# Expert-phase handshake: the y_done, y_added and gelu semaphores each start from one extra increment, and all their waits are renumbered

A Trainium2 kernel in raw Bass, reviewed for correctness before it was run.

## The reference

~~~python
import numpy as np
import jax
import jax.numpy as jnp
def _softmax(x, axis=-1):
    return jax.nn.softmax(x, axis=axis)
def _gelu(x):
    return jax.nn.gelu(x, approximate=True)
def _silu(x):
    return jax.nn.silu(x)
def _sigmoid(x):
    return jax.nn.sigmoid(x)
def _layernorm(x, axis=-1, eps=1e-05):
    m = jnp.mean(x, axis=axis, keepdims=True)
    v = jnp.var(x, axis=axis, keepdims=True)
    return (x - m) / jnp.sqrt(v + eps)
def _scatter_add(tgt, idx, src, axis=0):
    return tgt.at[idx].add(src)
def _segment_sum(src, seg, n):
    return jax.ops.segment_sum(src, seg, n)
kernel_name = 'mk_vit_tower_d1_tok_img768_r4_faa3a1'
def setup_inputs(seed: int=0):
    np.random.seed(seed)
    _w = jnp.asarray
    def _rec_inputs():
        import jax
        import jax.numpy as jnp
        _rk = jax.random.key(seed)
        x = -1.80045e-05 + 0.999906 * jax.random.normal(jax.random.fold_in(_rk, 1), (64, 3, 96, 96), jnp.float32)
        return x
    x = _rec_inputs()
    def _L0_tok_setup():
        import jax, jax.numpy as jnp
        import numpy as np
        IMAGE_SIZE = 96
        PATCH = 16
        CHANNELS = 3
        TOKEN_DIM = 192
        NUM_PATCHES = (IMAGE_SIZE // PATCH) ** 2
        PATCH_DIM = CHANNELS * PATCH * PATCH
        N_TOKENS = NUM_PATCHES + 1
        def _fixed_pos_embedding(n_tokens, dim):
            i = np.arange(n_tokens, dtype=np.float32)[:, None]
            j = np.arange(dim, dtype=np.float32)[None, :]
            j_even = np.where(j % 2 == 0, j, j - 1)
            angle = i / np.power(10000.0, j_even / dim)
            tab = np.where(j % 2 == 0, np.sin(angle), np.cos(angle)).astype(np.float32)
            return jnp.asarray(tab)
        def _make_patches(image):
            B, C, H, Wd = image.shape
            p = PATCH
            hp, wp = (H // p, Wd // p)
            x = image.reshape(B, C, hp, p, wp, p)
            x = x.transpose(0, 1, 2, 4, 3, 5)
            return x.reshape(B, hp * wp, C * p * p)
        key = jax.random.key(seed)
        k_img, k_w, k_b, k_cls = jax.random.split(key, 4)
        image = jax.random.normal(k_img, (128, CHANNELS, IMAGE_SIZE, IMAGE_SIZE), dtype=jnp.float32)
        W = jax.random.normal(k_w, (TOKEN_DIM, PATCH_DIM), dtype=jnp.float32) / np.sqrt(PATCH_DIM)
        b = jax.random.normal(k_b, (TOKEN_DIM,), dtype=jnp.float32) * 0.01
        class_token = jax.random.normal(k_cls, (1, TOKEN_DIM), dtype=jnp.float32)
        pos_embedding = _fixed_pos_embedding(N_TOKENS, TOKEN_DIM)
        return {'image': image, 'W': W, 'b': b, 'class_token': class_token, 'pos_embedding': pos_embedding}
    _L0_tok_all = _L0_tok_setup()
    _L0_tok_in = {k: v for k, v in _L0_tok_all.items() if k in ('W', 'b', 'class_token', 'pos_embedding')}
    del _L0_tok_all
    def _L0_attn_setup():
        import jax, jax.numpy as jnp
        import numpy as np
        N_HEADS = 12
        HIDDEN = 192
        HEAD_DIM = HIDDEN // N_HEADS
        B, S = (4, 512)
        key = jax.random.key(seed)
        ks = jax.random.split(key, 7)
        bound = 1.0 / np.sqrt(HIDDEN)
        inputs = jax.random.normal(ks[0], (B, S, HIDDEN), dtype=jnp.float32)
        Wq = jax.random.uniform(ks[1], (HIDDEN, HIDDEN), jnp.float32, -bound, bound)
        bq = jax.random.uniform(ks[2], (HIDDEN,), jnp.float32, -bound, bound)
        Wk = jax.random.uniform(ks[3], (HIDDEN, HIDDEN), jnp.float32, -bound, bound)
        bk = jax.random.uniform(ks[4], (HIDDEN,), jnp.float32, -bound, bound)
        Wv = jax.random.uniform(ks[5], (HIDDEN, HIDDEN), jnp.float32, -bound, bound)
        bv = jax.random.uniform(ks[6], (HIDDEN,), jnp.float32, -bound, bound)
        return {'inputs': inputs, 'Wq': Wq, 'bq': bq, 'Wk': Wk, 'bk': bk, 'Wv': Wv, 'bv': bv}
    _L0_attn_all = _L0_attn_setup()
    _L0_attn_in = {k: v for k, v in _L0_attn_all.items() if k in ('Wq', 'bq', 'Wk', 'bk', 'Wv', 'bv')}
    del _L0_attn_all
    def _L0_ffn_setup():
        import jax, jax.numpy as jnp
        import numpy as np
        DIM = 192
        HEADS = 12
        EXPERTS = 8
        HID = 768
        TOP_K = 2
        LN_EPS = 1e-05
        def _layer_norm(x, g, b):
            mu = x.mean(-1, keepdims=True)
            var = ((x - mu) ** 2).mean(-1, keepdims=True)
            return (x - mu) * jax.lax.rsqrt(var + LN_EPS) * g + b
        def _attention(x, qkv_w, qkv_b, proj_w, proj_b):
            B, N, C = x.shape
            hd = C // HEADS
            qkv = (x @ qkv_w + qkv_b).reshape(B, N, 3, HEADS, hd).transpose(2, 0, 3, 1, 4)
            q, k, v = (qkv[0], qkv[1], qkv[2])
            attn = jax.nn.softmax(jnp.einsum('bhnd,bhmd->bhnm', q, k) * hd ** (-0.5), axis=-1)
            o = jnp.einsum('bhnm,bhmd->bhnd', attn, v).transpose(0, 2, 1, 3).reshape(B, N, C)
            return o @ proj_w + proj_b
        def _moe_mlp(xn, gate_w, w1, b1, w2, b2):
            T = xn.shape[0]
            logits = xn @ gate_w
            top_logits, top_idx = jax.lax.top_k(logits, TOP_K)
            top_gates = jax.nn.softmax(top_logits, axis=-1)
            gates = jnp.zeros((T, EXPERTS), xn.dtype).at[jnp.arange(T)[:, None], top_idx].set(top_gates)
            h = jax.nn.gelu(jnp.einsum('td,edh->teh', xn, w1) + b1, approximate=False)
            y = jnp.einsum('teh,ehd->ted', h, w2) + b2
            return jnp.einsum('ted,te->td', y, gates)
        key = jax.random.key(seed)
        ks = jax.random.split(key, 16)
        s = 0.02
        return {'x': jax.random.normal(ks[0], (8, 196, DIM), jnp.float32), 'ln1_g': jnp.ones((DIM,), jnp.float32), 'ln1_b': jnp.zeros((DIM,), jnp.float32), 'qkv_w': jax.random.normal(ks[1], (DIM, 3 * DIM), jnp.float32) * s, 'qkv_b': jnp.zeros((3 * DIM,), jnp.float32), 'proj_w': jax.random.normal(ks[2], (DIM, DIM), jnp.float32) * s, 'proj_b': jnp.zeros((DIM,), jnp.float32), 'ln2_g': jnp.ones((DIM,), jnp.float32), 'ln2_b': jnp.zeros((DIM,), jnp.float32), 'gate_w': jax.random.normal(ks[3], (DIM, EXPERTS), jnp.float32) * s, 'w1': jax.random.normal(ks[4], (EXPERTS, DIM, HID), jnp.float32) * s, 'b1': jnp.zeros((EXPERTS, HID), jnp.float32), 'w2': jax.random.normal(ks[5], (EXPERTS, HID, DIM), jnp.float32) * s, 'b2': jnp.zeros((EXPERTS, DIM), jnp.float32)}
    _L0_ffn_all = _L0_ffn_setup()
    _L0_ffn_in = {k: v for k, v in _L0_ffn_all.items() if k in ('ln1_g', 'ln1_b', 'qkv_w', 'qkv_b', 'proj_w', 'proj_b', 'ln2_g', 'ln2_b', 'gate_w', 'w1', 'b1', 'w2', 'b2')}
    del _L0_ffn_all
    return {'x': x, 'L0_tok_W': _L0_tok_in['W'], 'L0_tok_b': _L0_tok_in['b'], 'L0_tok_class_token': _L0_tok_in['class_token'], 'L0_tok_pos_embedding': _L0_tok_in['pos_embedding'], 'L0_attn_Wq': _L0_attn_in['Wq'], 'L0_attn_bq': _L0_attn_in['bq'], 'L0_attn_Wk': _L0_attn_in['Wk'], 'L0_attn_bk': _L0_attn_in['bk'], 'L0_attn_Wv': _L0_attn_in['Wv'], 'L0_attn_bv': _L0_attn_in['bv'], 'L0_ffn_ln1_g': _L0_ffn_in['ln1_g'], 'L0_ffn_ln1_b': _L0_ffn_in['ln1_b'], 'L0_ffn_qkv_w': _L0_ffn_in['qkv_w'], 'L0_ffn_qkv_b': _L0_ffn_in['qkv_b'], 'L0_ffn_proj_w': _L0_ffn_in['proj_w'], 'L0_ffn_proj_b': _L0_ffn_in['proj_b'], 'L0_ffn_ln2_g': _L0_ffn_in['ln2_g'], 'L0_ffn_ln2_b': _L0_ffn_in['ln2_b'], 'L0_ffn_gate_w': _L0_ffn_in['gate_w'], 'L0_ffn_w1': _L0_ffn_in['w1'], 'L0_ffn_b1': _L0_ffn_in['b1'], 'L0_ffn_w2': _L0_ffn_in['w2'], 'L0_ffn_b2': _L0_ffn_in['b2']}
def reference(x, L0_tok_W, L0_tok_b, L0_tok_class_token, L0_tok_pos_embedding, L0_attn_Wq, L0_attn_bq, L0_attn_Wk, L0_attn_bk, L0_attn_Wv, L0_attn_bv, L0_ffn_ln1_g, L0_ffn_ln1_b, L0_ffn_qkv_w, L0_ffn_qkv_b, L0_ffn_proj_w, L0_ffn_proj_b, L0_ffn_ln2_g, L0_ffn_ln2_b, L0_ffn_gate_w, L0_ffn_w1, L0_ffn_b1, L0_ffn_w2, L0_ffn_b2):
    import jax
    import jax.numpy as jnp
    def _L0_tok_ref(image, W, b, class_token, pos_embedding):
        import jax, jax.numpy as jnp
        import numpy as np
        IMAGE_SIZE = 96
        PATCH = 16
        CHANNELS = 3
        TOKEN_DIM = 192
        NUM_PATCHES = (IMAGE_SIZE // PATCH) ** 2
        PATCH_DIM = CHANNELS * PATCH * PATCH
        N_TOKENS = NUM_PATCHES + 1
        def _fixed_pos_embedding(n_tokens, dim):
            i = np.arange(n_tokens, dtype=np.float32)[:, None]
            j = np.arange(dim, dtype=np.float32)[None, :]
            j_even = np.where(j % 2 == 0, j, j - 1)
            angle = i / np.power(10000.0, j_even / dim)
            tab = np.where(j % 2 == 0, np.sin(angle), np.cos(angle)).astype(np.float32)
            return jnp.asarray(tab)
        def _make_patches(image):
            B, C, H, Wd = image.shape
            p = PATCH
            hp, wp = (H // p, Wd // p)
            x = image.reshape(B, C, hp, p, wp, p)
            x = x.transpose(0, 1, 2, 4, 3, 5)
            return x.reshape(B, hp * wp, C * p * p)
        patches = _make_patches(image)
        tokens = jnp.einsum('bnd,td->bnt', patches, W) + b
        B = tokens.shape[0]
        cls = jnp.broadcast_to(class_token[None, :, :], (B, 1, TOKEN_DIM))
        tokens = jnp.concatenate([cls, tokens], axis=1)
        return tokens + pos_embedding[None, :, :]
    def _L0_attn_ref(inputs, Wq, bq, Wk, bk, Wv, bv):
        import jax, jax.numpy as jnp
        import numpy as np
        N_HEADS = 12
        HIDDEN = 192
        HEAD_DIM = HIDDEN // N_HEADS
        B, S = (4, 512)
        b, s, d = inputs.shape
        h, hd = (N_HEADS, HEAD_DIM)
        def proj(W, bias):
            y = inputs @ W.T + bias
            return y.reshape(b, s, h, hd).transpose(0, 2, 1, 3)
        q = proj(Wq, bq)
        k = proj(Wk, bk)
        v = proj(Wv, bv)
        scale = 1.0 / jnp.sqrt(jnp.asarray(hd, inputs.dtype))
        scores = jnp.einsum('bhqd,bhkd->bhqk', q, k) * scale
        attn = jax.nn.softmax(scores, axis=-1)
        out = jnp.einsum('bhqk,bhkd->bhqd', attn, v)
        return out.transpose(0, 2, 1, 3).reshape(b, s, d)
    def _L0_ffn_ref(x, ln1_g, ln1_b, qkv_w, qkv_b, proj_w, proj_b, ln2_g, ln2_b, gate_w, w1, b1, w2, b2):
        import jax, jax.numpy as jnp
        import numpy as np
        DIM = 192
        HEADS = 12
        EXPERTS = 8
        HID = 768
        TOP_K = 2
        LN_EPS = 1e-05
        def _layer_norm(x, g, b):
            mu = x.mean(-1, keepdims=True)
            var = ((x - mu) ** 2).mean(-1, keepdims=True)
            return (x - mu) * jax.lax.rsqrt(var + LN_EPS) * g + b
        def _attention(x, qkv_w, qkv_b, proj_w, proj_b):
            B, N, C = x.shape
            hd = C // HEADS
            qkv = (x @ qkv_w + qkv_b).reshape(B, N, 3, HEADS, hd).transpose(2, 0, 3, 1, 4)
            q, k, v = (qkv[0], qkv[1], qkv[2])
            attn = jax.nn.softmax(jnp.einsum('bhnd,bhmd->bhnm', q, k) * hd ** (-0.5), axis=-1)
            o = jnp.einsum('bhnm,bhmd->bhnd', attn, v).transpose(0, 2, 1, 3).reshape(B, N, C)
            return o @ proj_w + proj_b
        def _moe_mlp(xn, gate_w, w1, b1, w2, b2):
            T = xn.shape[0]
            logits = xn @ gate_w
            top_logits, top_idx = jax.lax.top_k(logits, TOP_K)
            top_gates = jax.nn.softmax(top_logits, axis=-1)
            gates = jnp.zeros((T, EXPERTS), xn.dtype).at[jnp.arange(T)[:, None], top_idx].set(top_gates)
            h = jax.nn.gelu(jnp.einsum('td,edh->teh', xn, w1) + b1, approximate=False)
            y = jnp.einsum('teh,ehd->ted', h, w2) + b2
            return jnp.einsum('ted,te->td', y, gates)
        B, N, C = x.shape
        x = x + _attention(_layer_norm(x, ln1_g, ln1_b), qkv_w, qkv_b, proj_w, proj_b)
        xn = _layer_norm(x, ln2_g, ln2_b).reshape(B * N, C)
        moe_out = _moe_mlp(xn, gate_w, w1, b1, w2, b2).reshape(B, N, C)
        return x + moe_out
    h = _L0_tok_ref(x, L0_tok_W, L0_tok_b, L0_tok_class_token, L0_tok_pos_embedding)
    h = h + _L0_attn_ref(_layernorm(h, axis=-1), L0_attn_Wq, L0_attn_bq, L0_attn_Wk, L0_attn_bk, L0_attn_Wv, L0_attn_bv)
    h = h + _L0_ffn_ref(_layernorm(h, axis=-1), L0_ffn_ln1_g, L0_ffn_ln1_b, L0_ffn_qkv_w, L0_ffn_qkv_b, L0_ffn_proj_w, L0_ffn_proj_b, L0_ffn_ln2_g, L0_ffn_ln2_b, L0_ffn_gate_w, L0_ffn_w1, L0_ffn_b1, L0_ffn_w2, L0_ffn_b2)
    return h
_drawn_inputs = setup_inputs
def setup_inputs(seed=0):
    import zlib
    import numpy as np
    out = dict(_drawn_inputs(seed))
    spreads = {'L0_ffn_ln1_g': (1.0, 0.6),
     'L0_ffn_ln1_b': (0.0, 0.8),
     'L0_ffn_qkv_b': (0.0, 0.488),
     'L0_ffn_proj_b': (0.0, 0.1),
     'L0_ffn_ln2_g': (1.0, 0.6),
     'L0_ffn_ln2_b': (0.0, 0.667),
     'L0_ffn_b1': (0.0, 0.8),
     'L0_ffn_b2': (0.0, 0.1)}
    factors = {'L0_tok_b': 5.802, 'L0_attn_bq': 25.726, 'L0_attn_bk': 64.0, 'L0_ffn_qkv_w': 3.041}
    for name, (base, spread) in spreads.items():
        noise = np.random.default_rng([zlib.crc32(name.encode()), seed]).standard_normal(out[name].shape)
        drawn = base * np.exp(spread * noise) if base else spread * noise
        out[name] = jnp.asarray(drawn.astype(out[name].dtype))
    for name, factor in factors.items():
        out[name] = (out[name] * factor).astype(out[name].dtype)
    return out
~~~

## The kernel before

This version passed the check below.

~~~python
import numpy as np
import concourse.bass as bass
from concourse import mybir
from contextlib import ExitStack
IMAGES, CHANNELS, SIDE, PATCH = 64, 3, 96, 16
PER_SIDE = SIDE // PATCH
PATCHES = PER_SIDE * PER_SIDE
TOK = PATCHES + 1
DIM, HEADS = 192, 12
HD = DIM // HEADS
EXPERTS, HID = 8, 768
PIX = CHANNELS * PATCH * PATCH
P = 128
TI = 3
TT = TI * TOK
NT = -(-IMAGES // TI)
TAIL = (IMAGES - (NT - 1) * TI) * TOK
GT = 2
NG = NT // GT
KC = PIX // P
D1 = DIM - P
AUG = D1 + 4
SLOT = 32
SH = P // SLOT
MT = HEADS // SH
VW = HD + 1
BIG = float(2 ** 40)
EPS = 1e-5
RSTD_OPS = 8
HC = HID // P
BT = 2
BLK = BT * TT
NB = NT // BT
def inside(t, off):
    return not isinstance(t, int) or 0 <= t + off < NT
def build(nc, x, pos, tok_b, cls, w_emb, wqk_a, wqk_b, wv_a, wv_b, ln1, ln2, proj, gate, w1, b1, w2, b2,
          ident_in, aug_in, iota_in, out):
    f32 = mybir.dt.float32
    u32 = mybir.dt.uint32
    ALU, ACT, AX = mybir.AluOpType, mybir.ActivationFunctionType, mybir.AxisListType.X
    ctx = ExitStack()
    with ctx:
        def sb(name, shape, dt=f32):
            return ctx.enter_context(nc.sbuf_tensor(name, shape, dt))
        def sem(name):
            return ctx.enter_context(nc.semaphore(name))
        ident = sb("ident", [P, P])
        posb = sb("posb", [TT, DIM])
        bias_cls = sb("bias_cls", [TT, DIM])
        wemb = sb("wemb", [P, KC, DIM])
        wqka = sb("wqka", [P, 2, 2 * MT * P])
        wqkb = sb("wqkb", [AUG, 2, 2 * MT * P])
        wva = sb("wva", [P, 2, HEADS * VW])
        wvb = sb("wvb", [AUG, 2, HEADS * VW])
        lnw = sb("lnw", [P, 2, 4])
        projw = sb("projw", [P, 2, DIM])
        gatew = sb("gatew", [P, 2, EXPERTS])
        b2s = sb("b2s", [AUG, 2, DIM])
        iota = sb("iota", [TT, NT, EXPERTS])
        patches = sb("patches", [P, 2, GT, KC, TT])
        h = sb("h", [TT, NT, DIM])
        xall = sb("xall", [TT, NT, DIM])
        oall = sb("oall", [TT, NT, DIM])
        stats = sb("stats", [TT, 4, NT, 2, 3])
        mean = sb("mean", [TT, 4, NT])
        rstd = sb("rstd", [TT, 4, NT])
        gap = sb("gap", [TT, NT])
        half = sb("half", [TT, NT])
        xn = sb("xn", [TT, 2, DIM])
        xt_a = sb("xt_a", [P, 2, TT])
        xt_b = sb("xt_b", [AUG, 2, TT])
        qx = sb("qx", [P, 2, MT, SH, TT])
        kt = sb("kt", [P, 2, MT, TT])
        vt = sb("vt", [TT, 2, HEADS, VW])
        mx = sb("mx", [TT, MT, P])
        pt = sb("pt", [TT, HEADS, TT])
        rs = sb("rs", [TT, HEADS])
        onorm = sb("onorm", [TT, DIM])
        xnt_a = sb("xnt_a", [P, NT * TT])
        xnt_b = sb("xnt_b", [AUG, NT * TT])
        logits = sb("logits", [TT, NT, EXPERTS])
        first = sb("first", [TT, NT, EXPERTS])
        second = sb("second", [TT, NT, EXPERTS])
        gm = sb("gm", [TT, 4, NT])
        gates = sb("gates", [TT, NT, EXPERTS])
        w1s = sb("w1s", [P, 2, 2, HID])
        w2s = sb("w2s", [P, 2, HC, DIM])
        ht = sb("ht", [P, 1, HC, BLK])
        res = h
        bank = [ctx.enter_context(nc.psum_tensor(f"bank{i}", [P, 512], f32)) for i in range(5)]
        s_ps = ctx.enter_context(nc.psum_tensor("s_ps", [P, 3, 512], f32))
        allbanks = [b[:, :] for b in bank] + [s_ps[:, i, :] for i in range(3)]
        v_ps, q_ps, k_ps, o_ps, m_ps = bank
        consts = sem("consts")
        wemb_in, wqkv_in, late_in = sem("wemb_in"), sem("wqkv_in"), sem("late_in")
        x_in = [sem("x_in0"), sem("x_in1")]
        zeroed, posb_a, posb_ready = sem("zeroed"), sem("posb_a"), sem("posb_ready")
        half_set = sem("half_set")
        em_done, ea_done = sem("em_done"), sem("ea_done")
        block = ctx.enter_context(nc.Block())
        L = [dict((n, sem(f"{n}_{l}")) for n in (
            "stat", "rstd", "xn", "t_done", "xt", "q_done", "k_done", "v_done", "q_ready", "k_ready",
            "v_ready", "s_done", "max", "mt_done", "m_ready", "st_done", "exp", "av", "rec", "nrm", "norm"))
            for l in range(2)]
        x0, xstat, xrstd = sem("x0"), sem("xstat"), sem("xrstd")
        ot_done, ot_ready, pj_done, x2, x2stat, x2rstd, resd = (
            sem(n) for n in ("ot_done", "ot_ready", "pj_done", "x2", "x2stat", "x2rstd", "resd"))
        nn, nt_done, nt_ready, g_done, logits_in, gchain, gdiff, gexp = (
            sem(n) for n in ("nn", "nt_done", "nt_ready", "g_done", "logits_in", "gchain", "gdiff", "gexp"))
        w_in = [sem("w_in0"), sem("w_in1")]
        h_done, gelu, y_done, y_added, stored = (sem(n) for n in ("h_done", "gelu", "y_done", "y_added", "stored"))
        CONSTS = 16 * (1 + 2 * TI + 4)
        @block.sync
        def _(sp):
            def load_group(g, p):
                sp.dma_start(patches[:, p].rearrange("p g c t -> p (g c t)"),
                             x[bass.ds(g, 1), :, :].rearrange("a p n -> (a p) n")).then_inc(x_in[p], 16)
            load_group(0, 0)
            sp.dma_start(ident[:, :], ident_in).then_inc(consts, 16)
            sp.dma_start(wemb[:, :, :], w_emb.rearrange("(c p) d -> p c d", p=P)).then_inc(wemb_in, 16)
            load_group(1, 1)
            for i in range(TI):
                sp.dma_start(posb[i * TOK:(i + 1) * TOK, :], pos).then_inc(consts, 16)
            sp.dma_start(bias_cls[:, :], tok_b).then_inc(posb_a, 16)
            sp.wait_ge(posb_a, 16)
            for i in range(TI):
                sp.dma_start(bias_cls[i * TOK:i * TOK + 1, :], cls).then_inc(consts, 16)
            for i in range(2):
                sp.dma_start(xt_b[D1:AUG, i, :], aug_in[:, 0:TT]).then_inc(consts, 16)
            sp.dma_start(xnt_b[D1:AUG, :], aug_in).then_inc(consts, 16)
            sp.dma_start(iota[:, :, :], iota_in).then_inc(consts, 16)
            sp.dma_start(wqka[:, :, :], wqk_a.rearrange("l p n -> p l n")).then_inc(wqkv_in, 16)
            sp.dma_start(wqkb[:, :, :], wqk_b.rearrange("l p n -> p l n")).then_inc(wqkv_in, 16)
            sp.dma_start(wva[:, :, :], wv_a.rearrange("l p n -> p l n")).then_inc(wqkv_in, 16)
            sp.dma_start(wvb[:, :, :], wv_b.rearrange("l p n -> p l n")).then_inc(wqkv_in, 16)
            sp.dma_start(lnw[:, 0, :], ln1).then_inc(late_in, 16)
            sp.dma_start(lnw[:, 1, :], ln2).then_inc(late_in, 16)
            sp.dma_start(projw[:, 0, :], proj[0:P, :]).then_inc(late_in, 16)
            sp.dma_start(projw[0:D1 + 1, 1, :], proj[P:, :]).then_inc(late_in, 16)
            sp.dma_start(gatew[:, 0, :], gate[0:P, :]).then_inc(late_in, 16)
            sp.dma_start(gatew[0:D1, 1, :], gate[P:, :]).then_inc(late_in, 16)
            with sp.Fori(2, NG - 1, 2) as g:
                for p in range(2):
                    sp.wait_ge(em_done, (g + p - 1) * GT)
                    load_group(g + p, p)
            sp.wait_ge(em_done, (NG - 2) * GT)
            load_group(NG - 1, 0)
            def load_expert(e, p):
                sp.dma_start(w1s[:, p, 0, :], w1[e, 0:P, :]).then_inc(w_in[p], 16)
                sp.dma_start(w1s[0:D1, p, 1, :], w1[e, P:, :]).then_inc(w_in[p], 16)
                sp.dma_start(w1s[D1:D1 + 1, p, 1, :], b1[bass.ds(e, 1), :]).then_inc(w_in[p], 16)
                sp.dma_start(b2s[D1:D1 + 1, p, :], b2[bass.ds(e, 1), :]).then_inc(w_in[p], 16)
                sp.dma_start(w2s[:, p, :, :], w2[e].rearrange("(c p) d -> p c d", p=P)).then_inc(w_in[p], 16)
            for e in range(2):
                load_expert(e, e)
            with sp.Fori(2, EXPERTS - 1, 2) as e:
                for p in range(2):
                    sp.wait_ge(y_done, (e + (p - 1)) * NB)
                    load_expert(e + p, p)
            with sp.Fori(0, NT - 1) as t:
                sp.wait_ge(y_added, (EXPERTS - 1) * NT + t + 1)
                sp.dma_start(out[bass.ds(t, 1), :, :].rearrange("a t d -> (a t) d"),
                             res[:, bass.ds(t, 1), :].rearrange("p a d -> p (a d)")).then_inc(stored, 16)
            sp.wait_ge(y_added, EXPERTS * NT)
            sp.dma_start(out[NT - 1, 0:TAIL, :], res[0:TAIL, NT - 1, :]).then_inc(stored, 16)
            sp.wait_ge(stored, 16 * NT)
        @block.tensor
        def _(pe):
            def embed(g, p):
                pe.wait_ge(x_in[p], 8 * (g - p) + 16)
                for j in range(GT):
                    if not isinstance(g, int) or g >= 1:
                        pe.wait_ge(ea_done, g * GT + j - 1)
                    for c in range(KC):
                        last = nc.tensor.matmul(allbanks[6 + j % 2][0:TT, 0:DIM],
                                                patches[:, p, j, c, :], wemb[:, c, :],
                                                start=(c == 0), stop=(c == KC - 1))
                    last.then_inc(em_done, 1)
            pe.wait_ge(consts, CONSTS)
            pe.wait_ge(wemb_in, 16)
            embed(0, 0)
            with pe.Fori(1, NG - 1, 2) as g:
                embed(g, 1)
                embed(g + 1, 0)
            pe.wait_ge(wqkv_in, 64)
            for l in range(2):
                s = L[l]
                def tr(t, p):
                    pe.wait_ge(s["xn"], t + 1)
                    if not isinstance(t, int) or t >= 1:
                        pe.wait_ge(s["xt"], t)
                    nc.tensor.transpose(o_ps[:, 256:256 + TT], xn[:, p, 0:P], ident[0:TT, 0:TT])
                    nc.tensor.transpose(o_ps[0:D1, 384:384 + TT], xn[:, p, P:DIM],
                                        ident[0:TT, 0:TT]).then_inc(s["t_done"], 1)
                def qkv(t, p):
                    pe.wait_ge(s["xt"], t + 1)
                    for o, ps, name in ((0, q_ps, "q_done"), (MT, k_ps, "k_done")):
                        for m in range(MT):
                            c0 = (o + m) * P
                            nc.tensor.matmul(ps[:, m * TT:(m + 1) * TT], wqka[:, l, c0:c0 + P], xt_a[:, p, :],
                                             start=True, stop=False)
                            last = nc.tensor.matmul(ps[:, m * TT:(m + 1) * TT], wqkb[:, l, c0:c0 + P],
                                                    xt_b[:, p, :], start=False, stop=True)
                        last.then_inc(s[name], 1)
                    if not isinstance(t, int) or t >= 1:
                        pe.wait_ge(s["v_ready"], t)
                    nc.tensor.matmul(v_ps[0:TT, 0:HEADS * VW], xt_a[:, p, :], wva[:, l, :], start=True, stop=False)
                    nc.tensor.matmul(v_ps[0:TT, 0:HEADS * VW], xt_b[:, p, :], wvb[:, l, :], start=False,
                                     stop=True).then_inc(s["v_done"], 1)
                def scores(t, p):
                    pe.wait_ge(s["q_ready"], t + 1)
                    pe.wait_ge(s["k_ready"], t + 1)
                    for m in range(MT):
                        if not isinstance(t, int) or t >= 1:
                            pe.wait_ge(s["exp"], 3 * t - 2 + m)
                        for i in range(SH):
                            last = nc.tensor.matmul(s_ps[0:TT, m, i * TT:(i + 1) * TT], qx[:, p, m, i, :],
                                                    kt[:, p, m, :], start=True, stop=True)
                        last.then_inc(s["s_done"], 1)
                def max_t(t):
                    pe.wait_ge(s["max"], t + 1)
                    for m in range(MT):
                        last = nc.tensor.transpose(m_ps[:, m * TT:(m + 1) * TT], mx[:, m, :], ident[0:TT, 0:TT])
                    last.then_inc(s["mt_done"], 1)
                def scores_t(t, p):
                    pe.wait_ge(s["m_ready"], t + 1)
                    for m in range(MT):
                        nc.tensor.matmul(s_ps[0:TT, m, 0:SH * TT], kt[:, p, m, :],
                                         qx[:, p, m, :, :].rearrange("p i t -> p (i t)"),
                                         start=True, stop=True).then_inc(s["st_done"], 1)
                def attend(t, p):
                    pe.wait_ge(s["exp"], 3 * t + 3)
                    pe.wait_ge(s["v_ready"], t + 1)
                    if not isinstance(t, int) or t >= 1:
                        pe.wait_ge(s["norm"], t)
                    for hd in range(HEADS):
                        last = nc.tensor.matmul(o_ps[0:TT, hd * VW:(hd + 1) * VW], pt[:, hd, :], vt[:, p, hd, :],
                                                start=True, stop=True)
                    last.then_inc(s["av"], 1)
                def step(t, p):
                    scores(t, p)
                    if inside(t, 1):
                        qkv(t + 1, 1 - p)
                    max_t(t)
                    if inside(t, -1):
                        attend(t - 1, 1 - p)
                    if inside(t, 2):
                        tr(t + 2, p)
                    scores_t(t, p)
                tr(0, 0)
                tr(1, 1)
                qkv(0, 0)
                step(0, 0)
                with pe.Fori(1, NT - 4, 2) as t:
                    step(t, 1)
                    step(t + 1, 0)
                for t in range(NT - 3, NT):
                    step(t, t % 2)
                attend(NT - 1, 1)
            pe.wait_ge(late_in, 16 * 6)
            def oproj(t, p):
                pe.wait_ge(ot_ready, t + 1)
                if not isinstance(t, int) or t >= 2:
                    pe.wait_ge(x2, t - 1)
                nc.tensor.matmul(bank[2 + p][0:TT, 0:DIM], xt_a[:, p, :], projw[:, 0, :], start=True, stop=False)
                nc.tensor.matmul(bank[2 + p][0:TT, 0:DIM], xt_b[0:D1 + 1, p, :], projw[0:D1 + 1, 1, :],
                                 start=False, stop=True).then_inc(pj_done, 1)
            def pair(first, second):
                def two(t):
                    first(t + 1, 1)
                    second(t, 0)
                    first(t + 2, 0)
                    second(t + 1, 1)
                first(0, 0)
                two(0)
                with pe.Fori(2, NT - 3, 2) as t:
                    two(t)
                first(NT - 1, 1)
                second(NT - 2, 0)
                second(NT - 1, 1)
            def oproj_t(t, p):
                pe.wait_ge(nn, t + 1)
                if not isinstance(t, int) or t >= 2:
                    pe.wait_ge(ot_ready, t - 1)
                nc.tensor.transpose(bank[p][:, 0:TT], xn[:, p, 0:P], ident[0:TT, 0:TT])
                nc.tensor.transpose(bank[p][0:D1, P:P + TT], xn[:, p, P:DIM], ident[0:TT, 0:TT]).then_inc(ot_done, 1)
            pair(oproj_t, oproj)
            def n_t(t, p):
                pe.wait_ge(nn, NT + t + 1)
                if not isinstance(t, int) or t >= 2:
                    pe.wait_ge(nt_ready, t - 1)
                nc.tensor.transpose(bank[p][:, 0:TT], xn[:, p, 0:P], ident[0:TT, 0:TT])
                nc.tensor.transpose(bank[p][0:D1, P:P + TT], xn[:, p, P:DIM], ident[0:TT, 0:TT]).then_inc(nt_done, 1)
            def n_g(t, p):
                pe.wait_ge(nt_ready, t + 1)
                if not isinstance(t, int) or t >= 2:
                    pe.wait_ge(logits_in, t - 1)
                nc.tensor.matmul(bank[2 + p][0:TT, 0:EXPERTS], xt_a[:, p, :], gatew[:, 0, :], start=True, stop=False)
                nc.tensor.matmul(bank[2 + p][0:TT, 0:EXPERTS], xt_b[0:D1, p, :], gatew[0:D1, 1, :],
                                 start=False, stop=True).then_inc(g_done, 1)
            pair(n_t, n_g)
            def ex_h(col, p, n):
                if not isinstance(n, int) or n >= 1:
                    pe.wait_ge(gelu, n)
                for c in range(HC):
                    o = s_ps[:, c // 2, (c % 2) * BLK:(c % 2 + 1) * BLK]
                    nc.tensor.matmul(o, w1s[:, p, 0, c * P:(c + 1) * P], xnt_a[:, bass.ds(col, BLK)],
                                     start=True, stop=False)
                    last = nc.tensor.matmul(o, w1s[0:D1 + 1, p, 1, c * P:(c + 1) * P],
                                            xnt_b[0:D1 + 1, bass.ds(col, BLK)], start=False, stop=True)
                last.then_inc(h_done, 1)
            def ex_y(p, n):
                pe.wait_ge(gelu, n + 1)
                if not isinstance(n, int) or n >= 1:
                    pe.wait_ge(y_added, BT * n)
                for j in range(BT):
                    for c in range(HC):
                        nc.tensor.matmul(bank[j][0:TT, 0:DIM], ht[:, 0, c, j * TT:(j + 1) * TT],
                                         w2s[:, p, c, :], start=(c == 0), stop=False)
                    last = nc.tensor.matmul(bank[j][0:TT, 0:DIM], xt_b[D1:D1 + 1, 0, :], b2s[D1:D1 + 1, p, :],
                                            start=False, stop=True)
                last.then_inc(y_done, 1)
            with pe.Fori(0, EXPERTS - 1, 2) as e:
                for p in range(2):
                    with pe.Fori(0, NB) as b:
                        n = pe.snap((e + p) * NB + b)
                        col = pe.snap(b * BLK)
                        pe.wait_ge(w_in[p], 40 * e + 80)
                        ex_h(col, p, n)
                        ex_y(p, n)
        @block.vector
        def _(dve):
            V = nc.vector
            def emb_add(t, j):
                dve.wait_ge(em_done, t + 1)
                V.tensor_tensor(h[:, bass.ds(t, 1), :].rearrange("p a d -> p (a d)"),
                                allbanks[6 + j][0:TT, 0:DIM], posb[:, :], ALU.add).then_inc(ea_done, 1)
                tile_stats(h, t, 0, ea_done, L[0]["stat"])
            def tile_stats(src, t, which, written, stat_s):
                dve.wait_ge(written, t + 1)
                dve.wait_ge(zeroed, 2)
                V.bn_stats(stats[:, which, bass.ds(t, 1)].rearrange("p a h c -> p (a h c)"),
                           src[:, bass.ds(t, 1), :].rearrange("p a d -> p (a d)")).then_inc(stat_s, 1)
            def normalise(src, t, p, which, done):
                V.tensor_scalar(xn[:, p, :], src[:, bass.ds(t, 1), :].rearrange("p a d -> p (a d)"),
                                mean[:, which, bass.ds(t, 1)],
                                rstd[:, which, bass.ds(t, 1)], ALU.subtract, ALU.mult).then_inc(done, 1)
            V.memset(qx[:, :, :, :, :], 0.0).then_inc(zeroed, 1)
            V.memset(mx[:, :, :], 0.0).then_inc(zeroed, 1)
            dve.wait_ge(zeroed, 2)
            dve.wait_ge(consts, CONSTS)
            V.tensor_tensor(posb[:, :], posb[:, :], bias_cls[:, :], ALU.add).then_inc(posb_ready, 1)
            dve.wait_ge(posb_ready, 1)
            with dve.Fori(0, NT - 1, 2) as t:
                emb_add(t, 0)
                emb_add(t + 1, 1)
            dve.wait_ge(late_in, 16 * 6)
            for l in range(2):
                s = L[l]
                src, which = (h, 0) if l == 0 else (xall, 2)
                if l == 1:
                    dve.wait_ge(xrstd, RSTD_OPS)
                    with dve.Fori(0, NT) as t:
                        V.tensor_scalar(xall[:, bass.ds(t, 1), :].rearrange("p a d -> p (a d)"),
                                        h[:, bass.ds(t, 1), :].rearrange("p a d -> p (a d)"),
                                        mean[:, 1, bass.ds(t, 1)],
                                        rstd[:, 1, bass.ds(t, 1)], ALU.subtract, ALU.mult).then_inc(x0, 1)
                        tile_stats(xall, t, 2, x0, s["stat"])
                def ln(t, p):
                    normalise(src, t, p, which, s["xn"])
                def xt_ev(t, p):
                    dve.wait_ge(s["t_done"], t + 1)
                    if l == 0:
                        V.tensor_copy(xt_a[:, p, :], o_ps[:, 256:256 + TT])
                        V.tensor_copy(xt_b[0:D1, p, :], o_ps[0:D1, 384:384 + TT]).then_inc(s["xt"], 1)
                    else:
                        V.tensor_scalar(xt_a[:, p, :], o_ps[:, 256:256 + TT], lnw[:, 0, 0:1], lnw[:, 0, 1:2],
                                        ALU.mult, ALU.add)
                        V.tensor_scalar(xt_b[0:D1, p, :], o_ps[0:D1, 384:384 + TT], lnw[0:D1, 0, 2:3],
                                        lnw[0:D1, 0, 3:4], ALU.mult, ALU.add).then_inc(s["xt"], 1)
                def k_ev(t, p):
                    dve.wait_ge(s["k_done"], t + 1)
                    V.tensor_copy(kt[:, p, :, :].rearrange("p m t -> p (m t)"),
                                  k_ps[:, 0:MT * TT]).then_inc(s["k_ready"], 1)
                def v_ev(t, p):
                    dve.wait_ge(s["v_done"], t + 1)
                    if not isinstance(t, int) or t >= 2:
                        dve.wait_ge(s["av"], t - 1)
                    V.tensor_copy(vt[:, p, :, :].rearrange("p h d -> p (h d)"),
                                  v_ps[0:TT, 0:HEADS * VW]).then_inc(s["v_ready"], 1)
                def maxes(t):
                    for m in range(MT):
                        dve.wait_ge(s["s_done"], 3 * t + m + 1)
                        last = V.tensor_reduce(
                            mx[:, m, :].rearrange("p (i c) -> p i c", c=SLOT)[:, :, 0:1],
                            s_ps[0:TT, m, 0:SH * TT].rearrange("p (i t) -> p i t", t=TT), AX, ALU.max, negate=True)
                    last.then_inc(s["max"], 1)
                def take(t):
                    dve.wait_ge(s["av"], t + 1)
                    o = o_ps[0:TT, 0:HEADS * VW].rearrange("p (h d) -> p h d", d=VW)
                    V.reciprocal(rs[:, :], o[:, :, HD:VW].rearrange("p h a -> p (h a)")).then_inc(s["rec"], 1)
                    dve.wait_ge(s["rec"], t + 1)
                    tile = (onorm[:, :] if l == 0 else
                            oall[:, bass.ds(t, 1), :].rearrange("p a d -> p (a d)"))
                    V.tensor_tensor(tile.rearrange("p (h d) -> p h d", d=HD), o[:, :, 0:HD],
                                    rs[:, :].rearrange("p (h a) -> p h a", a=1).to_broadcast([TT, HEADS, HD]),
                                    ALU.mult).then_inc(s["norm"], 1)
                    if l == 0:
                        dve.wait_ge(s["norm"], t + 1)
                        ht_ = h[:, bass.ds(t, 1), :].rearrange("p a d -> p (a d)")
                        V.tensor_tensor(ht_, ht_, onorm[:, :], ALU.add).then_inc(s["nrm"], 1)
                        tile_stats(h, t, 1, s["nrm"], xstat)
                def step(t, p):
                    maxes(t)
                    if inside(t, 1):
                        k_ev(t + 1, 1 - p)
                        v_ev(t + 1, 1 - p)
                    if inside(t, 2):
                        xt_ev(t + 2, p)
                    if inside(t, -1):
                        take(t - 1)
                    if inside(t, 3):
                        ln(t + 3, 1 - p)
                dve.wait_ge(s["rstd"], RSTD_OPS)
                ln(0, 0)
                ln(1, 1)
                xt_ev(0, 0)
                ln(2, 0)
                xt_ev(1, 1)
                k_ev(0, 0)
                v_ev(0, 0)
                step(0, 0)
                with dve.Fori(1, NT - 4, 2) as t:
                    step(t, 1)
                    step(t + 1, 0)
                for t in range(NT - 3, NT):
                    step(t, t % 2)
                take(NT - 1)
            def pair(zero, first, second):
                def two(t):
                    first(t + 1, 1)
                    zero(t + 2, 0)
                    second(t, 0)
                    first(t + 2, 0)
                    zero(t + 3, 1)
                    second(t + 1, 1)
                zero(0, 0)
                zero(1, 1)
                first(0, 0)
                two(0)
                with dve.Fori(2, NT - 3, 2) as t:
                    two(t)
                first(NT - 1, 1)
                second(NT - 2, 0)
                second(NT - 1, 1)
            dve.wait_ge(L[1]["norm"], NT)
            def o_cp(t, p):
                V.tensor_copy(xn[:, p, :], oall[:, bass.ds(t, 1), :].rearrange("p a d -> p (a d)")).then_inc(nn, 1)
            def o_ev(t, p):
                dve.wait_ge(ot_done, t + 1)
                if not isinstance(t, int) or t >= 2:
                    dve.wait_ge(pj_done, t - 1)
                V.tensor_copy(xt_a[:, p, :], bank[p][:, 0:TT])
                V.tensor_copy(xt_b[0:D1, p, :], bank[p][0:D1, P:P + TT]).then_inc(ot_ready, 1)
            def o_add(t, p):
                dve.wait_ge(pj_done, t + 1)
                xs = xall[:, bass.ds(t, 1), :].rearrange("p a d -> p (a d)")
                V.tensor_tensor(xs, bank[2 + p][0:TT, 0:DIM], xs, ALU.add).then_inc(x2, 1)
                tile_stats(xall, t, 3, x2, x2stat)
                hs = h[:, bass.ds(t, 1), :].rearrange("p a d -> p (a d)")
                V.tensor_tensor(hs, hs, xs, ALU.add).then_inc(resd, 1)
            pair(o_cp, o_ev, o_add)
            dve.wait_ge(x2rstd, RSTD_OPS)
            def n_ln(t, p):
                normalise(xall, t, p, 3, nn)
            def n_ev(t, p):
                dve.wait_ge(nt_done, t + 1)
                if not isinstance(t, int) or t >= 2:
                    dve.wait_ge(g_done, t - 1)
                V.tensor_scalar(xt_a[:, p, :], bank[p][:, 0:TT], lnw[:, 1, 0:1], lnw[:, 1, 1:2], ALU.mult, ALU.add)
                V.tensor_scalar(xt_b[0:D1, p, :], bank[p][0:D1, P:P + TT], lnw[0:D1, 1, 2:3], lnw[0:D1, 1, 3:4],
                                ALU.mult, ALU.add)
                V.tensor_scalar(xnt_a[:, bass.ds(t * TT, TT)], bank[p][:, 0:TT], lnw[:, 1, 0:1], lnw[:, 1, 1:2],
                                ALU.mult, ALU.add)
                V.tensor_scalar(xnt_b[0:D1, bass.ds(t * TT, TT)], bank[p][0:D1, P:P + TT], lnw[0:D1, 1, 2:3],
                                lnw[0:D1, 1, 3:4], ALU.mult, ALU.add).then_inc(nt_ready, 1)
            def n_gate(t, p):
                dve.wait_ge(g_done, t + 1)
                V.tensor_copy(logits[:, bass.ds(t, 1), :].rearrange("p a e -> p (a e)"),
                              bank[2 + p][0:TT, 0:EXPERTS]).then_inc(logits_in, 1)
            dve.wait_ge(resd, NT)
            pair(n_ln, n_ev, n_gate)
            chained = [0]
            def link(ins):
                ins.then_inc(gchain, 1)
                chained[0] += 1
                dve.wait_ge(gchain, chained[0])
            def wide(a):
                return a.rearrange("p (t a) -> p t a", a=1).to_broadcast([TT, NT, EXPERTS])
            def find(onehot, top_):
                link(V.tensor_reduce(top_, logits[:, :, :], AX, ALU.max))
                link(V.tensor_tensor(onehot, logits[:, :, :], wide(top_), ALU.is_equal))
                link(V.tensor_scalar(onehot, onehot, -float(EXPERTS), float(EXPERTS), ALU.mult, ALU.add))
                link(V.tensor_tensor(onehot, onehot, iota[:, :, :], ALU.add))
                link(V.tensor_reduce(gm[:, 3, :], onehot, AX, ALU.min))
                link(V.tensor_tensor(onehot, iota[:, :, :], wide(gm[:, 3, :]), ALU.is_equal))
            dve.wait_ge(logits_in, NT)
            find(first[:, :, :], gm[:, 0, :])
            link(V.tensor_scalar(second[:, :, :], first[:, :, :], -1.0, 1.0, ALU.mult, ALU.add))
            link(V.tensor_tensor(logits[:, :, :], logits[:, :, :], second[:, :, :], ALU.mult))
            link(V.tensor_scalar(second[:, :, :], first[:, :, :], -3.0e38, None, ALU.mult))
            link(V.tensor_tensor(logits[:, :, :], logits[:, :, :], second[:, :, :], ALU.add))
            find(second[:, :, :], gm[:, 1, :])
            V.tensor_tensor(gm[:, 1, :], gm[:, 1, :], gm[:, 0, :], ALU.subtract).then_inc(gdiff, 1)
            dve.wait_ge(gexp, 1)
            link(V.tensor_scalar(gm[:, 0, :], gm[:, 1, :], 1.0, None, ALU.add))
            link(V.reciprocal(gm[:, 0, :], gm[:, 0, :]))
            link(V.tensor_tensor(gm[:, 1, :], gm[:, 1, :], gm[:, 0, :], ALU.mult))
            link(V.tensor_tensor(first[:, :, :], first[:, :, :], wide(gm[:, 0, :]), ALU.mult))
            link(V.tensor_tensor(second[:, :, :], second[:, :, :], wide(gm[:, 1, :]), ALU.mult))
            link(V.tensor_tensor(gates[:, :, :], first[:, :, :], second[:, :, :], ALU.add))
            with dve.Fori(0, EXPERTS) as e:
                with dve.Fori(0, NB) as b:
                    dve.wait_ge(y_done, e * NB + b + 1)
                    for j in range(BT):
                        hs = h[:, bass.ds(b * BT + j, 1), :].rearrange("p a d -> p (a d)")
                        g1 = gates[:, bass.ds(b * BT + j, 1), bass.ds(e, 1)].rearrange("p a e -> p (a e)")
                        V.scalar_tensor_tensor(out=hs, in0=bank[j][0:TT, 0:DIM], scalar=g1, in1=hs,
                                               op0=ALU.mult, op1=ALU.add).then_inc(y_added, 1)
        @block.scalar
        def _(act):
            A = nc.scalar
            act.wait_ge(zeroed, 2)
            for l in range(2):
                s = L[l]
                def q_ev(t, p):
                    act.wait_ge(s["q_done"], t + 1)
                    for i in range(SH):
                        last = A.copy(qx[i * SLOT:(i + 1) * SLOT, p, :, i, :],
                                      q_ps[i * SLOT:(i + 1) * SLOT, 0:MT * TT].rearrange("p (m t) -> p m t", t=TT))
                    last.then_inc(s["q_ready"], 1)
                def m_ev(t, p):
                    act.wait_ge(s["mt_done"], t + 1)
                    for i in range(SH):
                        last = A.copy(qx[i * SLOT:i * SLOT + 1, p, :, i, :],
                                      m_ps[i * SLOT:i * SLOT + 1, 0:MT * TT].rearrange("p (m t) -> p m t", t=TT))
                    last.then_inc(s["m_ready"], 1)
                def exps(t):
                    for m in range(MT):
                        act.wait_ge(s["st_done"], 3 * t + m + 1)
                        A.activation(pt[:, m * SH:(m + 1) * SH, :].rearrange("p h t -> p (h t)"),
                                     s_ps[0:TT, m, 0:SH * TT], ACT.Exp, scale=HD ** -0.5).then_inc(s["exp"], 1)
                def step(t, p):
                    if inside(t, 1):
                        q_ev(t + 1, 1 - p)
                    m_ev(t, p)
                    exps(t)
                q_ev(0, 0)
                step(0, 0)
                with act.Fori(1, NT - 4, 2) as t:
                    step(t, 1)
                    step(t + 1, 0)
                for t in range(NT - 3, NT):
                    step(t, t % 2)
            act.wait_ge(gdiff, 1)
            A.activation(gm[:, 1, :], gm[:, 1, :], ACT.Exp).then_inc(gexp, 1)
            with act.Fori(0, EXPERTS * NB) as n:
                act.wait_ge(h_done, n + 1)
                if True:
                    act.wait_ge(y_done, n)
                A.activation(ht[:, 0, :, :].rearrange("p (a c) t -> p a c t", c=2),
                             s_ps[:, :, 0:2 * BLK].rearrange("p a (c t) -> p a c t", c=2),
                             ACT.Gelu).then_inc(gelu, 1)
        @block.gpsimd
        def _(pool):
            pool.memset(half[:, :], -0.5).then_inc(half_set, 1)
            pool.wait_ge(half_set, 1)
            for which, stat_s, done in ((0, L[0]["stat"], L[0]["rstd"]), (1, xstat, xrstd),
                                        (2, L[1]["stat"], L[1]["rstd"]), (3, x2stat, x2rstd)):
                pool.wait_ge(stat_s, NT)
                def col(h_, c):
                    return stats[:, which, :, h_, c:c + 1].rearrange("p t a -> p (t a)")
                var = rstd[:, which, :]
                steps = (
                    lambda: pool.tensor_tensor(mean[:, which, :], col(0, 1), col(1, 1), ALU.add),
                    lambda: pool.tensor_scalar(mean[:, which, :], mean[:, which, :], 0.5, None, ALU.mult),
                    lambda: pool.tensor_tensor(gap[:, :], col(0, 1), mean[:, which, :], ALU.subtract),
                    lambda: pool.tensor_tensor(gap[:, :], gap[:, :], gap[:, :], ALU.mult),
                    lambda: pool.tensor_tensor(var, col(0, 2), col(1, 2), ALU.add),
                    lambda: pool.tensor_scalar(var, var, 1.0 / DIM, EPS, ALU.mult, ALU.add),
                    lambda: pool.tensor_tensor(var, var, gap[:, :], ALU.add),
                    lambda: pool.tensor_tensor(var, var, half[:, :], ALU.pow),
                )
                for n, op in enumerate(steps):
                    op().then_inc(done, 1)
                    if n + 1 < len(steps):
                        pool.wait_ge(done, n + 1)
def _slots(wa, ba, wb, bb):
    w = np.zeros((DIM + 4, 2, MT, SH, SLOT), np.float32)
    for n, (wm, bm) in enumerate(((wa, ba), (wb, bb))):
        w[:DIM, n, :, :, 4:4 + HD] = wm.reshape(DIM, MT, SH, HD)
        w[DIM, n, :, :, 4:4 + HD] = bm.reshape(MT, SH, HD)
    w[DIM, 1, :, :, 0] = 1.0
    for i in range(TI):
        w[DIM + 1 + i, 0, :, :, 1 + i] = 1.0
        w[DIM, 1, :, :, 1 + i] = -BIG
        w[DIM + 1 + i, 1, :, :, 1 + i] = BIG
    return w.reshape(DIM + 4, 2 * MT * P)
def _values(wm, bm):
    w = np.zeros((DIM + 4, HEADS, VW), np.float32)
    w[:DIM, :, :HD] = wm.reshape(DIM, HEADS, HD)
    w[DIM, :, :HD] = bm.reshape(HEADS, HD)
    w[DIM, :, HD] = 1.0
    return w.reshape(DIM + 4, HEADS * VW)
def kernel(**inputs):
    import concourse.bacc as bacc
    from concourse.bass_utils import run_bass_kernel_spmd
    a = {k: np.asarray(v) for k, v in inputs.items()}
    qkv_w = a["L0_ffn_qkv_w"].reshape(DIM, 3, DIM)
    qkv_b = a["L0_ffn_qkv_b"].reshape(3, DIM)
    qk = np.stack([_slots(a["L0_attn_Wq"].T, a["L0_attn_bq"], a["L0_attn_Wk"].T, a["L0_attn_bk"]),
                   _slots(qkv_w[:, 0], qkv_b[0], qkv_w[:, 1], qkv_b[1])])
    vv = np.stack([_values(a["L0_attn_Wv"].T, a["L0_attn_bv"]), _values(qkv_w[:, 2], qkv_b[2])])
    def ln(g, b):
        w = np.zeros((P, 4), np.float32)
        w[:, 0], w[:, 1] = g[:P], b[:P]
        w[:D1, 2], w[:D1, 3] = g[P:], b[P:]
        return w
    aug = np.zeros((4, NT * TT), np.float32)
    aug[0] = 1.0
    for i in range(TI):
        aug[1 + i] = np.tile(np.repeat(np.arange(TI) == i, TOK), NT)
    pt = a["x"].reshape(IMAGES, CHANNELS, PER_SIDE, PATCH, PER_SIDE, PATCH).transpose(0, 1, 2, 4, 3, 5)
    px = np.zeros((NT * TI, TOK, PIX), np.float32)
    px[:IMAGES, 1:] = pt.reshape(IMAGES, PATCHES, PIX)
    px = px.reshape(NG, GT, TT, KC, P).transpose(0, 4, 1, 3, 2).reshape(NG, P, GT * KC * TT)
    arrays = {
        "x": px, "pos": a["L0_tok_pos_embedding"],
        "tok_b": np.repeat(a["L0_tok_b"].reshape(1, DIM), TT, 0), "cls": a["L0_tok_class_token"],
        "w_emb": a["L0_tok_W"].T,
        "wqk_a": qk[:, :P], "wqk_b": qk[:, P:], "wv_a": vv[:, :P], "wv_b": vv[:, P:],
        "ln1": ln(a["L0_ffn_ln1_g"], a["L0_ffn_ln1_b"]), "ln2": ln(a["L0_ffn_ln2_g"], a["L0_ffn_ln2_b"]),
        "proj": np.concatenate([a["L0_ffn_proj_w"], a["L0_ffn_proj_b"].reshape(1, DIM)]),
        "gate": a["L0_ffn_gate_w"], "w1": a["L0_ffn_w1"], "b1": a["L0_ffn_b1"],
        "w2": a["L0_ffn_w2"], "b2": a["L0_ffn_b2"],
        "ident": np.eye(P, dtype=np.float32), "aug": aug,
        "iota": np.tile(np.arange(EXPERTS, dtype=np.float32), (TT, NT, 1)),
    }
    arrays = {k: np.ascontiguousarray(v) for k, v in arrays.items()}
    nc = bacc.Bacc("TRN2", target_bir_lowering=False, num_devices=1)
    args = [nc.dram_tensor(f"in_{k}", v.shape, mybir.dt.from_np(v.dtype), kind="ExternalInput").ap()
            for k, v in arrays.items()]
    out = nc.dram_tensor("out", (NT, TT, DIM), mybir.dt.float32, kind="ExternalOutput").ap()
    build(nc, *args, out)
    r = run_bass_kernel_spmd(nc, [{f"in_{k}": v for k, v in arrays.items()}], core_ids=[0])
    return r.results[0]["out"].reshape(NT * TT, DIM)[:IMAGES * TOK].reshape(IMAGES, TOK, DIM)
~~~

## The change

The expert loop hands blocks between the tensor, scalar and vector engines with the counters `y_done`, `y_added` and `gelu`. The change gives each counter one initial increment from a small real instruction on the engine that owns it: a PE transpose, a DVE memset and an ACT copy. Every wait on these counters then rises by one, so the first trip waits for a real event instead of for zero. The loop bodies are uniform from trip 0, and the arithmetic of the model is unchanged.

~~~diff
--- before.py
+++ after.py
@@ -154,15 +154,15 @@
             for e in range(2):
                 load_expert(e, e)
             with sp.Fori(2, EXPERTS - 1, 2) as e:
                 for p in range(2):
-                    sp.wait_ge(y_done, (e + (p - 1)) * NB)
+                    sp.wait_ge(y_done, (e + (p - 1)) * NB + 1)
                     load_expert(e + p, p)
             with sp.Fori(0, NT - 1) as t:
-                sp.wait_ge(y_added, (EXPERTS - 1) * NT + t + 1)
+                sp.wait_ge(y_added, (EXPERTS - 1) * NT + t + 2)
                 sp.dma_start(out[bass.ds(t, 1), :, :].rearrange("a t d -> (a t) d"),
                              res[:, bass.ds(t, 1), :].rearrange("p a d -> p (a d)")).then_inc(stored, 16)
-            sp.wait_ge(y_added, EXPERTS * NT)
+            sp.wait_ge(y_added, EXPERTS * NT + 1)
             sp.dma_start(out[NT - 1, 0:TAIL, :], res[0:TAIL, NT - 1, :]).then_inc(stored, 16)
             sp.wait_ge(stored, 16 * NT)
         @block.tensor
         def _(pe):
@@ -298,22 +298,23 @@
                 nc.tensor.matmul(bank[2 + p][0:TT, 0:EXPERTS], xt_a[:, p, :], gatew[:, 0, :], start=True, stop=False)
                 nc.tensor.matmul(bank[2 + p][0:TT, 0:EXPERTS], xt_b[0:D1, p, :], gatew[0:D1, 1, :],
                                  start=False, stop=True).then_inc(g_done, 1)
             pair(n_t, n_g)
+            nc.tensor.transpose(bank[4][0:TT, 0:TT], ident[0:TT, 0:TT], ident[0:TT, 0:TT]).then_inc(y_done, 1)
             def ex_h(col, p, n):
                 if not isinstance(n, int) or n >= 1:
-                    pe.wait_ge(gelu, n)
+                    pe.wait_ge(gelu, n + 1)
                 for c in range(HC):
                     o = s_ps[:, c // 2, (c % 2) * BLK:(c % 2 + 1) * BLK]
                     nc.tensor.matmul(o, w1s[:, p, 0, c * P:(c + 1) * P], xnt_a[:, bass.ds(col, BLK)],
                                      start=True, stop=False)
                     last = nc.tensor.matmul(o, w1s[0:D1 + 1, p, 1, c * P:(c + 1) * P],
                                             xnt_b[0:D1 + 1, bass.ds(col, BLK)], start=False, stop=True)
                 last.then_inc(h_done, 1)
             def ex_y(p, n):
-                pe.wait_ge(gelu, n + 1)
+                pe.wait_ge(gelu, n + 2)
                 if not isinstance(n, int) or n >= 1:
-                    pe.wait_ge(y_added, BT * n)
+                    pe.wait_ge(y_added, BT * n + 1)
                 for j in range(BT):
                     for c in range(HC):
                         nc.tensor.matmul(bank[j][0:TT, 0:DIM], ht[:, 0, c, j * TT:(j + 1) * TT],
                                          w2s[:, p, c, :], start=(c == 0), stop=False)
@@ -517,12 +518,13 @@
             link(V.reciprocal(gm[:, 0, :], gm[:, 0, :]))
             link(V.tensor_tensor(gm[:, 1, :], gm[:, 1, :], gm[:, 0, :], ALU.mult))
             link(V.tensor_tensor(first[:, :, :], first[:, :, :], wide(gm[:, 0, :]), ALU.mult))
             link(V.tensor_tensor(second[:, :, :], second[:, :, :], wide(gm[:, 1, :]), ALU.mult))
+            V.memset(gm[:, 2, :], 0.0).then_inc(y_added, 1)
             link(V.tensor_tensor(gates[:, :, :], first[:, :, :], second[:, :, :], ALU.add))
             with dve.Fori(0, EXPERTS) as e:
                 with dve.Fori(0, NB) as b:
-                    dve.wait_ge(y_done, e * NB + b + 1)
+                    dve.wait_ge(y_done, e * NB + b + 2)
                     for j in range(BT):
                         hs = h[:, bass.ds(b * BT + j, 1), :].rearrange("p a d -> p (a d)")
                         g1 = gates[:, bass.ds(b * BT + j, 1), bass.ds(e, 1)].rearrange("p a e -> p (a e)")
                         V.scalar_tensor_tensor(out=hs, in0=bank[j][0:TT, 0:DIM], scalar=g1, in1=hs,
@@ -563,12 +565,12 @@
                 for t in range(NT - 3, NT):
                     step(t, t % 2)
             act.wait_ge(gdiff, 1)
             A.activation(gm[:, 1, :], gm[:, 1, :], ACT.Exp).then_inc(gexp, 1)
+            A.copy(gap[:, 0:1], ident[0:TT, 0:1]).then_inc(gelu, 1)
             with act.Fori(0, EXPERTS * NB) as n:
                 act.wait_ge(h_done, n + 1)
-                if True:
-                    act.wait_ge(y_done, n)
+                act.wait_ge(y_done, n + 1)
                 A.activation(ht[:, 0, :, :].rearrange("p (a c) t -> p a c t", c=2),
                              s_ps[:, :, 0:2 * BLK].rearrange("p a (c t) -> p a c t", c=2),
                              ACT.Gelu).then_inc(gelu, 1)
         @block.gpsimd
~~~

## The check

The check is the build for the chip, then a run in the instruction-level simulator with its race detector on. The run must end, and the outputs must be finite and agree with the reference within bounds. The ways it can end:

A. it passes
B. a data race: two accesses to the same memory (SBUF, PSUM or DRAM) that nothing orders, a PSUM bank conflict among them
C. a semaphore race: a wait that different increments can meet, or an increment or clear that is not ordered with a wait and can change what the wait sees
D. deadlock or hang: instructions wait on each other for ever, whether the build finds the cycle, the simulator stops, or the run times out
E. NaN or inf turns up in an output or on the way
F. wrong values: finite, but they differ from the reference by more than the check allows
G. a read of memory that was never written or still holds another tile's data, or an access out of bounds
H. the build refuses the kernel: no space, an operand or instruction that the hardware rules do not allow, or a check of the builder such as low-precision accumulation
I. the chip stops the program with an error

## The review, before the run

Sizes: NT = 22, BT = 2, NB = 11, so the expert loop has 88 blocks and 176 tile updates.

**Counts, block n from 0 to 87.**
- `y_done` comes only from PE: 1 from the new transpose, then 1 per block. Block n is finished at n + 2.
  - DVE waits `e * NB + b + 2`, which is n + 2.
  - ACT needs block n − 1 finished before it overwrites `ht`, and waits `n + 1`.
  - SP reloads buffer p after expert e+p−2, whose last block brings the count to (e+p−1)·11 + 1. That is the value it waits for.
- `gelu` comes only from ACT: 1 from the copy, then 1 per block. `ex_h` needs n earlier blocks read out of `s_ps` and waits `n + 1`. `ex_y` needs its own block and waits `n + 2`.
- `y_added` comes only from DVE: 1 from the memset, then 2 per block. `ex_y` waits `BT * n + 1`, so both banks have been drained. SP stores tile t of the last expert at 154 + t + 2, and the final tile at 177, which is the total.
- No wait on these three counters was left at its old value. From block 1 on, each wait requires the same real event as before.

**Semaphore races.** Each counter has one producing engine, which retires its increments in order. No second engine or DMA adds to them, so only one increment can meet a given threshold.

**Deadlock.** The transpose follows `pair(n_t, n_g)`. The ACT copy follows `gdiff`, which DVE raises from logits that PE has already produced. The DVE memset follows `gexp`, which ACT raises before its copy. For block 0, PE waits `gelu` ≥ 1, then ACT waits `h_done` ≥ 1 and `y_done` ≥ 1 (already there). PE then waits `gelu` ≥ 2 and `y_added` ≥ 1, and DVE waits `y_done` ≥ 2. Nothing in this chain waits on a later link.

**Memory touched by the new instructions.**
- `bank[4]` is `m_ps`. Its last reader is ACT's `m_ev(NT-1)` in layer 1, and PE passed `pe.wait_ge(s["m_ready"], t + 1)` in `scores_t` before getting here. The expert phase uses `bank[0]`, `bank[1]` and `s_ps`. DVE may still be draining banks 2 and 3 in `n_gate`, but those are other banks. Nobody reads the new result, and no accumulation group is open in bank 4.
- `gap[:, 0:1]` deserves the least trust, because it is Pool scratch now written by ACT. Pool's last read of `gap` is step 7 of the `x2rstd` pass. Pool waits for that step before step 8, and DVE waits `x2rstd` ≥ 8. DVE later raises `gdiff`, and ACT waits for it before the copy. The chain Pool → DVE → ACT is complete, and Pool has no later pass.
- `ident` read by ACT: ACT never waits on `consts` itself. DVE does, long before `gdiff`, so the DMA is ordered before the copy.
- `gm[:, 2, :]` is used nowhere else; `find` and the softmax use slots 0, 1 and 3. The memset sits between two linked operations but does not touch `chained`. The `gates` sum still has its own increment and wait.

**Operands.** The transpose is fp32 [111,111] into fp32 PSUM, 444 bytes within a 2 KiB bank, in the same form as the existing transposes. The copy is [111,1] SBUF to SBUF. The memset is fp32. There are no new allocations, and the wait expressions have the same register-plus-constant form as before.

**Reuse in flight.** `ht`, `s_ps`, `bank[0..1]`, `w1s`, `w2s` and `b2s` keep the ordering they had. The first trip is only more constrained: `ex_h(0)` now also waits for the gate difference, which costs a little overlap.

**Uninitialised reads and numerics.** `ident` is fully loaded, and none of the three dummy results is consumed. The output arithmetic is identical.

Chances: A 94%, B 2%, C 1%, D 1%, E 0.3%, F 0.5%, G 0.4%, H 0.6%, I 0.2%.
Forecast: A.

## The result

The version passed the check.

## Which parts matter

Each of these was run through the same check:

- the change without its part at lines 158 to 164 (from `sp.wait_ge(y_done, (e + (p - 1)) * NB)`) of the kernel before: failed with a data race ("RaceCondition: Single-core race (core 0) / WRITE(w1s) without proper synchronization with prior op READ(w1s) which is PE instruction #2594, but this WRITE is only synchronized with PE instructions through #2593. The current op is SDMA packets on HWDGE queue of SP (qSPDynamicHW) engines 0,1,2,3,4,5,6,7,8,9,10,11,12,13,14,15 (#44 on engine 0). / Prior Instruction I-1205 :  PE Matmult out=[dt.float32@s_ps_set:[[1536, 128], [1, 222]]] in=[dt.float32@xnt_a_set:R[PE_tmp_1203][[2442, 128], [1, 222]], dt.float32@w1s_set:[[3072, 128], [1, 128]]] start_tensor_calc")
- the change without its part at lines 302 to 304 (from `def ex_h(col, p, n):`) of the kernel before: deadlocked ("DeadlockException: Deadlock detected! / simulate(): machine quiescent with 6 timeline(s) still parked — deadlock: /   core 0 I-2426: parked on SemWait { wait: SyncWait { sync_type: semaphore, id: 176, ant_name: Some("y_done"), wait_mode: sem_ge_reg, wait_value: None, wait_reg: Some("Activation_tmp_2422") }, receive_overhead_ns: 8 }")
- the change without its part at lines 313 to 315 (from `pe.wait_ge(gelu, n + 1)`) of the kernel before: read memory that it had not written, or went out of bounds ("RuntimeError: Attempt to read data for sbuf tensor ht (id: 47) accessed memory that's uninitialized")

## Why

The version holds because each of the three counters gains exactly one increment and every wait on it rises by one. With 22 tiles and two per block there are 11 blocks per expert and 88 in all. `y_done` and `gelu` end at 89, `y_added` at 177. Three runs with a part left out show how much hangs on the offset.

**Expert weights.** `w1s` and `w2s` have two buffers. SP refills one after `sp.wait_ge(y_done, (e + (p - 1)) * NB + 1)`. For `e = 2`, `p = 0` this is 12: one for the transpose and 11 for expert 0's blocks. The old value, 11, is now met after only ten of them, while the eleventh block still reads buffer 0.

The run without the SP part failed so: a WRITE of `w1s` by SP's DMA against a READ of it by PE instruction #2594, with order established only through #2593. The failing read takes `xnt_a` and `w1s` into `s_ps`, which is a matmul of `ex_h`. The message does not name the expert.

**First trip of ACT and PE.** ACT raises `gelu` once by `A.copy`. Inside its loop, `act.wait_ge(y_done, n + 1)` stands before the GELU. On PE, `ex_h` stands before `ex_y`, and in `ex_y` the wait `pe.wait_ge(gelu, n + 2)` stands before `last.then_inc(y_done, 1)`.

With the transpose present, `y_done` is already 1. ACT runs the first GELU, `gelu` becomes 2, and PE goes on. Without it, ACT at `n = 0` needs `y_done` at 1. The first such increment is in PE's `ex_y`, behind a wait for `gelu` at 2, which only ACT's blocked GELU can supply.

The run without the part at lines 302 to 304 deadlocked with ACT parked on `y_done`, as this predicts. The inserted transpose stands directly before `def ex_h(col, p, n):`. That it left with the part is an inference: the looser `pe.wait_ge(gelu, n)` alone removes no increment, so it could not by itself starve ACT. The PE half of the cycle is read from the code, since the message prints only ACT's wait.

**`ht` before its first write.** `ex_y` at `n = 0` must wait for two `gelu` increments, the copy and the first real GELU. At the old `n + 1` the copy alone lets PE through. The run without the part at lines 313 to 315 read uninitialised `ht`.

**PSUM and scratch.** The transpose writes `bank[4]`, which is `m_ps`. Its last ACT reader is ordered before it by `pe.wait_ge(s["m_ready"], t + 1)` in the last `scores_t`. The copy writes `gap` after `act.wait_ge(gdiff, 1)`. DVE raises `gdiff` after `dve.wait_ge(x2rstd, RSTD_OPS)`, which covers Pool's last read of `gap`. That same chain puts DVE's wait on `consts` before ACT's read of `ident`. The memset writes `gm[:, 2, :]`, which nothing reads. The pass agrees with these chains.

**Not settled.** The part runs stop at their first failure. The store waits at `t + 2` and `+ 1`, and the `y_added` wait of `ex_y`, were left out only together with waits that failed first. Leaving out the memset, the ACT copy, DVE's `e * NB + b + 2` or ACT's `n + 1` was not run. Neither was leaving out the new `ex_h` wait alone; by reading, it would open no race on `s_ps`, since PE's own `ex_y` for block n − 1 comes first and already waits for `gelu` at n + 1, and block 0 has no earlier GELU to wait for.

## On a chip

The pass leaves open whether the outputs on the chip stay within the bounds. No chip run is shown.

## The review in hindsight

The forecast was right. The deciding step was the per-block count: "Block n is finished at n + 2", followed by checking every wait on each counter and concluding that "No wait on these three counters was left at its old value."

Two of the part runs confirm the thresholds it gave, for SP's reload and for `ex_y`. The third confirms its first-trip trace, in which ACT finds "`y_done` ≥ 1 (already there)": with that part left out, ACT parks on `y_done`.

It gave least trust to ACT's write of `gap`, and it closed that with the chain from Pool through DVE to ACT. The pass is consistent with this, though no run isolates it. Two of the failures shown came from waits left one low, and the third, by inference, from the missing transpose; none of them tests the write of `gap`.

## What to carry to other kernels

When a counter gains an initial increment, recompute every wait on it on every engine, the DMA queue's buffer reloads included. In the runs here, waits left one low gave a refill of a weight buffer that nothing ordered after PE's read of it, and a read of a tile before its first write. Trace the first trip across the engines as well: raised waits without the increment they count on left ACT parked for ever.
